# A change to a kernel

A Trainium2 kernel in Tile. Each change is traced through the code before it is run; then its result is given, and at the end why.

## The inputs

From the reference program:

~~~python
kernel_name = 'mk_adaln_d2_jaxref_r8_197e6f'
~~~

The reference program's inputs, by name, type and shape:

~~~text
L0_attn_x: float32 [16, 256, 128]
L0_attn_Wqkv: float32 [128, 384]
L0_attn_bqkv: float32 [384]
L0_attn_Wout: float32 [128, 128]
L0_attn_bout: float32 [128]
L0_attn_rel_emb: float32 [511, 8]
L0_ffn_router_w: float32 [128, 16]
L0_ffn_router_b: float32 [16]
L0_ffn_gate_up_proj: float32 [16, 128, 256]
L0_ffn_gate_up_bias: float32 [16, 256]
L0_ffn_down_proj: float32 [16, 128, 128]
L0_ffn_down_bias: float32 [16, 128]
L0_c: float32 [16, 128]
L0_wmod: float32 [128, 768]
L1_attn_Wk: float32 [128, 1024]
L1_attn_Wv: float32 [128, 1024]
L1_attn_Wo: float32 [1024, 128]
L1_attn_gate: float32 [16, 2]
L1_attn_freqs: float32 [16, 64]
L1_ffn_W_r: float32 [128, 128]
L1_ffn_W_k: float32 [128, 128]
L1_ffn_W_v: float32 [128, 128]
L1_ffn_mu_r: float32 [128]
L1_ffn_mu_k: float32 [128]
L1_c: float32 [16, 128]
L1_wmod: float32 [128, 768]
~~~

## The kernel

This version passes the check below. Parts that the changes do not touch are left out, as marked.

~~~python
import math
import struct
from contextlib import ExitStack
import concourse.bass as bass
import concourse.tile as tile
from concourse import mybir
from concourse.bass import ts
from concourse.masks import make_identity
from concourse._compat import with_exitstack
F32 = mybir.dt.float32
AF = mybir.ActivationFunctionType
ALU = mybir.AluOpType
# ... lines 13 to 15 left out
P = 128
B, T, D = 16, 256, 128
NIT = T // P
NCH = B // 2
EPS = 1e-5
NH, DH = 16, 8
NU, NS = 2, 2
NR = NU * NS
ONES = 16
QSCALE = 1.0 / math.sqrt(DH)
ROUTED = (2, 7)
NE, TOPK = 16, 4
ALPHA, LIMIT = 1.702, 7.0
# ... lines 29 to 34 stand in the diff
TWO_PI_IN = 6.283185
PI_IN = 3.1415925
TWO_PI_HI = 6.28125
TWO_PI_LO = TWO_PI - TWO_PI_HI
@with_exitstack
def tile_adaln_two_layers(ctx: ExitStack, tc: tile.TileContext, a: dict, out: bass.AP):
    nc = tc.nc
    const = ctx.enter_context(tc.tile_pool(name="const", bufs=1))
    small = ctx.enter_context(tc.tile_pool(name="small", bufs=4))
    later_loads = []
    def load(name, shape, src, later=False):
        t = const.tile(shape, F32, tag=name, name=name)
        if later:
            later_loads.append(lambda: nc.sync.dma_start(t, src))
# ... lines 49 to 51 left out
    ident = const.tile([P, P], F32, tag="ident", name="ident")
# ... lines 53 to 58 left out
    half_pi = const.tile([P, 1], F32, tag="half_pi", name="half_pi")
# ... lines 60 to 96 left out
    for b in range(4, B, 2):
        later_loads.append(lambda b=b: (load_x(b), load_x(b + 1)))
    freqs = load("freqs", [P, NJ], a["freqs"], later=True)
    gates = const.tile([P, NJ, 2], F32, tag="gates", name="gates")
    by_parity = a["gate"].rearrange("(j two) c -> two j c", two=2)
    for i in range(2):
        later_loads.append(
            lambda i=i: nc.sync.dma_start(gates[i * 64 : (i + 1) * 64], by_parity[i].partition_broadcast(64))
        )
    wr_now = load("wr_now", [P, D], a["WrT"], later=True)
    wk_now = load("wk_now", [P, D], a["WkT"], later=True)
# ... lines 108 to 110 left out
    def gated(dst, src, pool, tag):
        shape = list(dst.shape)
        sign = pool.tile(shape, F32, tag=f"{tag}_sign", name=f"{tag}_sign")
        nc.vector.tensor_scalar(sign, src, 0.0, 2.0, ALU.is_ge, ALU.mult)
        size = pool.tile(shape, F32, tag=f"{tag}_size", name=f"{tag}_size")
# ... lines 116 to 121 stand in the diff
        half = pool.tile([P, B], F32, tag=f"silu_half{n}", name=f"silu_half{n}")
        nc.vector.tensor_scalar(half, c, 0.5, None, ALU.mult)
        sc = pool.tile([P, B], F32, tag=f"silu{n}", name=f"silu{n}")
        nc.scalar.activation(sc, c, AF.Tanh, scale=0.5)
        nc.vector.scalar_tensor_tensor(sc, sc, 1.0, half, ALU.add, ALU.mult)
        return sc
    def modulation(n, wmod, sc, ks, psum):
        pm = psum.tile([P, len(ks), B], F32, tag="m", name=f"pmod{n}_{ks[0]}")
        for i, k in enumerate(ks):
            nc.tensor.matmul(pm[:, i, :], wmod[:, ts(k, D)], sc, start=True, stop=True)
        nc.vector.tensor_copy(mod[n][:, ks[0] : ks[-1] + 1, :], pm)
        for k in (1, 4):
            if k in ks:
                nc.vector.tensor_scalar(mod[n][:, k, :], mod[n][:, k, :], 1.0, None, ALU.add)
    def figures(c, tag):
        stats = small.tile([P, 4, nc.vector.BN_STATS_DIM], F32, tag="stats", name=f"stats_{tag}_{c}")
        mv = small.tile([P, 4, nc.vector.BN_AGGR_DIM], F32, tag="mv", name=f"mv_{tag}_{c}")
# ... lines 139 to 142 left out
    def normalizer(c, mv, pool, tag):
# ... lines 144 to 146 left out
        off = pool.tile([P, 4], F32, tag=f"mean_{tag}", name=f"mean_{tag}_{c}")
# ... lines 148 to 150 left out
    def normed(c, scale_off, pool, tag, place="hn3"):
        rstd, off = scale_off
        hn = pool.tile([P, 4, D], F32, tag=place, name=f"hn_{tag}_{c}")
        for i in range(4):
            nc.scalar.activation(
# ... lines 156 to 158 left out
                bias=off[:, i : i + 1],
                scale=rstd[:, i : i + 1],
            )
        return hn
    def turned(c, hn, psum, tag):
        pt = psum.tile([P, 4, P], F32, tag="m", name=f"pln_{tag}_{c}")
        for i in range(4):
            nc.tensor.transpose(pt[:, i, :], hn[:, i, :], ident)
        return pt
    def modulated(c, pt, shift, scale, dsts):
        for k in range(2):
            b = 2 * c + k
            nc.scalar.activation(
                dsts[k],
                pt[:, 2 * k : 2 * k + 2, :].rearrange("p i t -> p (i t)"),
                AF.Identity,
                bias=mod[1][:, shift, b : b + 1],
                scale=mod[1][:, scale, b : b + 1],
# ... lines 177 to 183 stand in the diff
            for i in range(parts):
                later_loads.append(lambda i=i: nc.sync.dma_start(t[:, ts(i, n), :], src[:, ts(i, n), :]))
            return t
        w_gu = load_moe("w_gu", [P, NE, 2 * D], a["gate_up"].rearrange("e h f -> h e f"), 8)
        b_gu = load_moe("b_gu", [P, 2, NE], a["gate_up_b"], 1)
        w_dn = load_moe("w_dn", [P, NE, D], a["down"].rearrange("e i h -> i e h"), 4)
        logits = moe_in.tile([P, 4 * NCH, NE], F32, tag="logits", name="logits")
        scores_of = moe_in.tile([P, 4 * NCH, NE], F32, tag="scores", name="scores")
        score = [scores_of[:, 4 * c : 4 * c + 4, :] for c in range(NCH)]
        logit = [logits[:, 4 * c : 4 * c + 4, :] for c in range(NCH)]
        def route(c, rt):
            m = 4 * (c - ROUTED[ROUTED.index(c) - 1] if c != ROUTED[0] else c + 1)
            lg = logits[:, 4 * c + 4 - m : 4 * c + 4, :]
            shape = [P, m, NE]
            def tl(nm):
                return rt.tile([P, m, NE], F32, tag=f"rt_{nm}", name=f"rt_{nm}_{c}", bufs=2 if nm == "left" else None)
            def tl1(nm, k=0):
                return rt.tile([P, m], F32, tag=f"rt_{nm}", name=f"rt_{nm}_{c}_{k}")
            def wide(t):
                return t.unsqueeze(2).to_broadcast(shape)
            left, top = lg, None
            for k in range(TOPK):
# ... lines 206 to 209 left out
                at = tl("at")
                nc.vector.tensor_tensor(at, left, wide(most), ALU.is_equal)
                nc.vector.tensor_tensor(at, at, ramp.unsqueeze(1).to_broadcast(shape), ALU.mult)
                yield "late"
                first = tl1("first", k)
                nc.vector.tensor_reduce(first, at, AX.X, ALU.max)
                nc.vector.tensor_tensor(at, at, wide(first), ALU.is_equal)
                yield "late"
                rest = tl("left")
                nc.vector.scalar_tensor_tensor(rest, at, GONE, left, ALU.mult, ALU.add)
                left = rest
            yield "late"
# ... lines 222 to 224 left out
            nc.vector.tensor_tensor(e, lg, wide(top), ALU.subtract)
            nc.scalar.activation(e, e, AF.Exp)
            nc.vector.tensor_tensor(e, e, chosen, ALU.mult)
            yield "late"
            total = tl1("total")
            nc.vector.tensor_reduce(total, e, AX.X, ALU.add)
# ... lines 231 to 239 stand in the diff
            for i in range(4):
                nc.tensor.transpose(psc[:, i, :], score[c][:, i, :], ident)
            scTs[c] = cross.tile([NE, 2 * T], F32, tag="scT", name=f"scT_{c}")
            nc.scalar.activation(scTs[c], psc.rearrange("e i t -> e (i t)"), AF.Copy, scale=1.0 / ALPHA)
            rows_[c] = dram.tile([NE, 2 * T], F32, tag="rows", name=f"scores_{c}")
            nc.sync.dma_start(rows_[c], scTs[c])
        def widened(q):
            c, h = divmod(q, NE // SOME)
            wide[q] = wide_pool.tile([P, SOME, 2 * T], F32, tag="wide", name=f"wide_{q}")
            nc.sync.dma_start(wide[q], rows_[c][h * SOME : (h + 1) * SOME, :].partition_broadcast(P))
        with ExitStack() as scope:
            ap = scope.enter_context(tc.tile_pool(name="attn", bufs=2))
            ap1 = scope.enter_context(tc.tile_pool(name="attn1", bufs=1))
            rt = scope.enter_context(tc.tile_pool(name="route", bufs=2))
            p_m = scope.enter_context(tc.tile_pool(name="pa_m", bufs=8, space=bass.MemoryType.PSUM))
            scope.enter_context(tc.manual_schedule(engines=IN_ORDER | {ENG.SP}))
            home = {"psum": p_m}
            def bank(shape, nm):
                return home["psum"].tile(shape, F32, tag="m", name=nm)
            v_aug = [ap1.tile([P, 4, NH, 32], F32, tag=f"v_aug{i}", name=f"v_aug{i}") for i in range(2)]
            maxima = [ap1.tile([P, NIT, 32], F32, tag=f"maxima{i}", name=f"maxima{i}") for i in range(3)]
            SOON = B - 4
# ... lines 262 to 278 left out
            def rest_of_setup():
# ... lines 280 to 291 left out
                bias = ap1.tile([P, D], F32, tag="bias", name="bias")
# ... lines 293 to 298 left out
                for q in range(4):
                    yield "late"
                    gates, biases = ga[SOON if q == 3 else 0]
# ... lines 302 to 328 left out
            def with_maxima(n, mx):
                b, r = rounds[n]
                c, k = divmod(b, 2)
                turned = ap.tile([P, NIT, 32], F32, tag="turned", name=f"turned_{n}", bufs=3)
                nc.vector.transpose(turned.rearrange("p i t -> p (i t)"), mx.rearrange("p i t -> p (i t)"))
                row = qs[c][r].rearrange("(g x) k t -> x g k t", x=32)[ONES, :, k, :]
                row = row.rearrange("g (i m t) -> m g i t", i=NIT, m=4)
# ... lines 336 to 355 left out
            def values(n, e):
# ... lines 357 to 360 left out
                at = 256 * u + 16 * s
# ... lines 362 to 384 left out
                hn = cross.tile([P, 4, D], F32, tag="hn4", name=f"hn_{tag}_{c}")
# ... lines 386 to 403 left out
            def scaled(c, hn, shift, scale, dst, tag):
                pt = bank([P, 4, P], f"pln_{tag}_{c}")
                for i in range(4):
                    nc.tensor.transpose(pt[:, i, :], hn[:, i, :], ident)
                for k in range(2):
                    b = 2 * c + k
                    nc.scalar.activation(
# ... lines 411 to 413 left out
                        bias=mod[0][:, shift, b : b + 1],
                        scale=mod[0][:, scale, b : b + 1],
# ... lines 416 to 419 left out
            def projected(c, hT, of):
                n = of.stop - of.start
                h2 = hT[:, of, :].rearrange("p k t -> p (k t)")
                at = f"{c}_{of.start}"
                for u in range(NU):
# ... lines 425 to 435 left out
                    pk = bank([P, n, T], f"pk_{at}_{u}")
# ... lines 437 to 448 left out
                pv = bank([P, 2 * n, D], f"pv_{at}")
# ... lines 450 to 460 left out
            def project_first(k, hT):
# ... lines 462 to 467 left out
                rstd, off = (small.tile([P, NIT], F32, tag=f"{nm}_1", name=f"{nm}_a0_{k}") for nm in ("rstd", "off"))
# ... lines 469 to 472 left out
                hn = cross.tile([P, NIT, D], F32, tag="hn4", name=f"hn_a0_{k}")
# ... lines 474 to 480 left out
                pt = bank([P, NIT, P], f"pln_a0_{k}")
                for i in range(NIT):
                    nc.tensor.transpose(pt[:, i, :], hn[:, i, :], ident)
                nc.scalar.activation(
# ... lines 485 to 487 left out
                    bias=mod[0][:, 0, k : k + 1],
                    scale=mod[0][:, 1, k : k + 1],
                )
                yield from projected(0, hT, slice(k, k + 1))
            def attn_end(b):
                o = outs.pop(b)
                yield "end"
                pt = bank([P, NIT, NU, P], f"pot_{b}")
# ... lines 496 to 502 left out
                on = cross.tile([P, NIT, NH, DH], F32, tag="heads", name=f"heads_{b}")
# ... lines 504 to 514 left out
                py = bank([P, NIT, D], f"py_{b}")
# ... lines 516 to 544 left out
            tasks = []
# ... lines 546 to 573 left out
            for n in range(len(rounds) + LAG + 1):
# ... lines 575 to 587 left out
                if n > LAG:
                    values(n - LAG - 1, es.pop(n - LAG - 1))
                take_step("mid")
                take_step("end")
                take_step("take", True)
# ... lines 593 to 600 stand in the diff
                take_step("after", True)
                take_step("late")
                if n == 1:
                    filled(1, nc.gpsimd)
                    later_constants()
# ... lines 606 to 612 stand in the diff
            nc.sync.dma_start(t, src)
# ... lines 614 to 619 stand in the diff
            mp3 = scope.enter_context(tc.tile_pool(name="moe3", bufs=3))
# ... lines 621 to 629 stand in the diff
                c, e = divmod(n, NE)
                h2 = hT2[c].rearrange("p k t -> p (k t)")
                pg = p_g.tile([P, N], F32, tag="g", name=f"pg_{n}")
                nc.tensor.matmul(pg, w_gu[:, e, 0 : 2 * D : 2], h2, start=True, stop=True)
                pu = p_u.tile([P, N], F32, tag="u", name=f"pup_{n}")
                nc.tensor.matmul(pu, w_gu[:, e, 1 : 2 * D : 2], h2, start=True, stop=True)
                g = mp3.tile([P, N], F32, tag="g", name=f"g_{n}")
                nc.vector.tensor_scalar(g, pg, b_gu[:, 0, e : e + 1], LIMIT, ALU.add, ALU.min)
                u = mp3.tile([P, N], F32, tag="u", name=f"u_{n}", bufs=4)
                nc.scalar.activation(u, pu, AF.Identity, bias=b_gu[:, 1, e : e + 1])
                nc.scalar.activation(pg, g, AF.Silu, scale=ALPHA)
                nc.gpsimd.tensor_scalar(u, u, LIMIT, -LIMIT, ALU.min, ALU.max)
                work[n] = pg, u
            def act(n):
                c, e = divmod(n, NE)
                pg, u = work.pop(n)
                nc.vector.scalar_tensor_tensor(u, u, 1.0, pg, ALU.add, ALU.mult)
                nc.gpsimd.tensor_tensor(u, u, wide[n // SOME][:, n % SOME, :], ALU.mult)
# ... lines 648 to 662 left out
            def into_stream(c, o):
                pt = p_m.tile([P, 2, NIT, D], F32, tag="m", name=f"pmo_{c}")
                for k in range(2):
                    for i in range(NIT):
                        nc.tensor.transpose(pt[:, k, i, :], o[:, k, ts(i, P)], ident)
                for k in range(2):
                    b = 2 * c + k
                    nc.vector.tensor_tensor(x[b], pt[:, k], x[b], ALU.add)
            times = late.tile([P, T], F32, tag="v_first1", name="times")
            nc.gpsimd.iota(times, [[1, T]], base=0, channel_multiplier=0, allow_small_or_imprecise_dtypes=True)
            def prepare():
                cT1 = mp.tile([P, B], F32, tag="cT1", name="cT1", bufs=1)
                nc.sync.dma_start(cT1, a["c1T"])
                wmod1 = late.tile([P, 6 * D], F32, tag="phasor1", name="wmod1")
# ... lines 677 to 680 left out
                yield
                modulation(1, wmod1, sc1, tuple(range(6)), p_m)
                yield
                gated(gaT1, mod[1][:, 2, :], behind, "ga1")
                yield
# ... lines 686 to 692 stand in the diff
                    yield
                    turns = mp.tile([P, 2, T], F32, tag="turns", name=f"turns{p}", bufs=1)
                    nc.scalar.activation(turns, theta, AF.Copy, bias=ROUND, scale=1.0 / TWO_PI)
                    yield
                    nc.scalar.activation(turns, turns, AF.Copy, bias=-ROUND)
                    yield
                    for part in (TWO_PI_HI, TWO_PI_LO):
                        nc.vector.scalar_tensor_tensor(theta, turns, -part, theta, ALU.mult, ALU.add)
# ... lines 701 to 713 stand in the diff
                    nc.scalar.activation(t, w, AF.Copy, scale=rest)
# ... lines 715 to 729 stand in the diff
            def first_steps():
                flat = hTs[0].rearrange("p k t -> p (k t)")
                for n in range(2):
                    another(late)
                    yield
                    yield from past_others()
                    pv = p_m.tile([P, 2, T], F32, tag="m", name=f"pv1_{n}")
                    nc.tensor.matmul(pv, w_v1[:, ts(n, P)], flat, start=True, stop=True)
                    v = late.tile([P, 2, T], F32, tag=f"v_first{n}", name=f"v_{n}")
                    nc.scalar.copy(v, pv)
                    firsts[n] = {"v": v}
                    yield
                    yield from past_others()
                    pk = p_m.tile([P, 2, T], F32, tag="m", name=f"pk1_{n}")
                    nc.tensor.matmul(pk, w_k1[:, ts(n, P)], flat, start=True, stop=True)
                    whole = mp.tile([P, 2, T], F32, tag="turns", name=f"whole_{n}", bufs=1)
                    nc.scalar.activation(whole, pk, AF.Copy, bias=ROUND)
                    off = whole
                    nc.vector.scalar_tensor_tensor(off, whole, ROUND, pk, ALU.subtract, ALU.subtract)
                    cs = phasor[n]
                    yield
                    nc.scalar.activation(cs[:, 1, :, 1:], off, AF.Sin, scale=-TWO_PI_IN)
                    yield
                    nc.scalar.activation(off, off, AF.Abs)
                    yield
                    nc.scalar.activation(cs[:, 0, :, 1:], off, AF.Sin, bias=half_pi, scale=-TWO_PI_IN)
                w = firsts[0]
                v2 = w["v"].unsqueeze(1).to_broadcast(both)
                for nm, bind in (
                    ("pos", rotor[:, 0, :, :].unsqueeze(2).to_broadcast(both)),
                    ("assoc", phasor[0][:, :, :, 0:T]),
                ):
                    w[nm] = late.tile(both, F32, tag=f"bound_first_{nm}", name=f"bound_{nm}_0")
                    for s in range(2):
                        yield
                        yield
                        nc.gpsimd.tensor_tensor(w[nm][:, s], v2[:, s], bind[:, s], ALU.mult)
            hTs, figs, hns = {}, {}, {}
# ... lines 768 to 774 stand in the diff
                nc.scalar.activation(cos, sin, AF.Abs)
                nc.scalar.activation(cos, cos, AF.Sin, bias=half_pi, scale=-1.0)
                nc.scalar.activation(sin, sin, AF.Sin)
            both = [P, 2, 2, T]
            firsts = {}
            phasor = []
            def another(pool):
                i = len(phasor)
                phasor.append(pool.tile([P, 2, 2, T + 1], F32, tag=f"phasor{i}", name=f"phasor{i}"))
# ... lines 784 to 789 stand in the diff
            home.update(psum=p_m)
            def last_end():
                c = NCH - 1
                for place in attn_end(2 * c + 1):
                    yield
                    if place != "end":
                        yield
                mv = figures(c, "f0")
                yield
                f = normalizer(c, mv, small, "f0")
                yield
                yield
                hn = normed(c, f, lp, "f0")
                yield
                scaled(c, hn, 3, 4, hT2[c], "f0")
                yield
                yield
                pl = routed(c)
# ... lines 808 to 822 stand in the diff
                    gate_up(n)
                if 1 <= n <= total:
                    act(n - 1)
                if 3 <= n <= total + 2:
                    down(n - 3)
                c, e = divmod(n, NE)
                if e == 2 and c:
                    o = chunk_end1(c - 1)
                if e == 3 and 1 <= c < NCH:
                    into_stream(c - 1, o)
                if e == 5 and c:
                    mv = figures(c - 1, "a1")
                if e == 7 and c:
# ... lines 836 to 849 stand in the diff
        p_mem, p_keep, ps_m, p_out, p_x = (
            scope.enter_context(tc.tile_pool(name=nm, bufs=n, space=bass.MemoryType.PSUM))
            for nm, n in (("ph_mem", 1), ("ph_keep", 1), ("ph_m", 2), ("ph_out", 1), ("ph_x", 2))
        )
        scope.enter_context(tc.manual_schedule(engines=IN_ORDER))
        two_ones = struct.unpack("<f", struct.pack("<I", 0x3F803F80))[0]
        keep_words = p_keep.tile([P, 4, T // 2], F32, tag="keep", name="keep")
        nc.vector.memset(keep_words, two_ones)
        nc.vector.memset(keep_words[:, :, 0:1], 1.0)
# ... lines 859 to 865 stand in the diff
            pk = ps_m.tile([P, 2 * T], F32, tag="m", name=f"pk1_{n}")
            pv = ps_m.tile([P, 2 * T], F32, tag="m", name=f"pv1_{n}")
            whole = hp.tile([P, 2 * T], F32, tag="whole", name=f"whole_{n}")
            v = hp.tile([P, 2, T], F32, tag="v", name=f"v_{n}")
            def keys():
                nc.tensor.matmul(pk, w_k1[:, ts(j, P)], hT, start=True, stop=True)
                nc.scalar.activation(whole, pk, AF.Copy, bias=ROUND)
            def values():
                nc.tensor.matmul(pv, w_v1[:, ts(j, P)], hT, start=True, stop=True)
                nc.scalar.copy(v.rearrange("p k t -> p (k t)"), pv)
            keys()
            values()
            work[n] = {"pk": pk, "whole": whole, "v": v}
        def phases(n):
            w = work[n]
            off = hp.tile([P, 2, T], F32, tag="off", name=f"off_{n}")
            flat = off.rearrange("p k t -> p (k t)")
            nc.vector.scalar_tensor_tensor(flat, w["whole"], ROUND, w["pk"], ALU.subtract, ALU.subtract)
            w["off"] = off
        def cosines(n):
            off = work[n]["off"]
            cs = phasor[n % 3]
# ... lines 888 to 892 left out
        def binders(n):
            w = work[n]
            v2 = w["v"].unsqueeze(1).to_broadcast(both)
            for nm, bind in (("pos", rot(n)), ("assoc", phasor[n % 3][:, :, :, 0:T])):
                w[nm] = hp.tile(both, F32, tag=f"bound_{nm}", name=f"bound_{nm}_{n}")
                nc.gpsimd.tensor_tensor(w[nm], v2, bind, ALU.mult)
        def summed(n, nm, dst):
            nc.vector.tensor_tensor_scan(
                dst.rearrange("p s k t -> p (s k t)"),
                keep.rearrange("p s t -> p (s t)"),
                work[n][nm].rearrange("p s k t -> p (s k t)"),
                0.0,
                ALU.mult,
                ALU.add,
            )
        def out_project(n, i, w, m):
            c, j = steps[n]
            if c not in pos:
                pos[c] = p_out.tile([P, 2 * T], F32, tag="out", name=f"pout_{c}")
            for k in range(2):
                nc.tensor.matmul(
                    pos[c],
# ... lines 915 to 921 stand in the diff
            o = hp.tile([P, 2, T], F32, tag="oT3", name=f"oT3_{c}")
            for k in range(2):
                b = 2 * c + k
                nc.scalar.activation(o[:, k, :], po[:, ts(k, T)], AF.Identity, scale=gaT1[:, b : b + 1])
            return o
        def with_tokens_first(c, o, nm, home=None):
            pool, tag = home or (p_x, "m")
            pt = pool.tile([P, 2, NIT, D], F32, tag=tag, name=f"{nm}_{c}")
            for k in range(2):
                for i in range(NIT):
                    nc.tensor.transpose(pt[:, k, i, :], o[:, k, ts(i, P)], ident)
            return pt
        def into_stream(b, pt):
            for i in range(NIT):
                nc.vector.scalar_tensor_tensor(
                    x[b][:, i, :], pt[:, i, :], inv_sqrt_t[:, i : i + 1], x[b][:, i, :], ALU.mult, ALU.add
                )
# ... lines 939 to 943 left out
        mix = {}
        def mixed(c, w_now, w_before, nm, p=None):
            hz = shifted[c % 2]
            if p is None:
                p = p_x.tile([P, 2, T], F32, tag="m", name=f"{nm}_{c}")
            nc.tensor.matmul(p, w_now, hz[:, :, 1:], start=True, stop=False)
            nc.tensor.matmul(p, w_before, hz[:, :, 0:T], start=False, stop=True)
            mix[c] = p
        def mix_means(c, pool=hp):
            total, less = (pool.tile([P, 4], F32, tag=f"{nm}_f1", name=f"{nm}_f1_{c}") for nm in ("total", "less"))
            unused = hp.tile([P, D], F32, tag="unused", name=f"unused_{c}", bufs=1)
            for i in range(4):
                nc.scalar.activation(unused, x[2 * c + i // 2][:, i % 2, :], AF.Copy, accum_out=total[:, i : i + 1])
            nc.scalar.activation(less, total, AF.Copy, scale=-1.0 / D)
            mix[c] = unused, less
        def mix_figures(c, pool=hp):
            unused, less = mix[c]
            off = pool.tile([P, 4], F32, tag="off_f1", name=f"off_f1_{c}")
            for i in range(4):
                nc.scalar.activation(
                    unused,
                    x[2 * c + i // 2][:, i % 2, :],
                    AF.Square,
                    bias=less[:, i : i + 1],
                    accum_out=off[:, i : i + 1],
                )
            nc.scalar.activation(off, off, AF.Copy, bias=EPS, scale=1.0 / D)
            mix[c] = less, off
        def mix_spread(c, pool=hp):
            less, off = mix[c]
            rstd = pool.tile([P, 4], F32, tag="rstd_f1", name=f"rstd_f1_{c}")
            nc.gpsimd.tensor_tensor(rstd, off, neg_half4, ALU.pow)
            nc.gpsimd.tensor_tensor(less, less, rstd, ALU.mult)
            mix[c] = rstd, less
        def mix_norm(c):
            mix[c] = normed(c, mix[c], hp, "f1", "hn_f1")
        def mix_tokens(c):
            hz = shifted[c % 2]
            modulated(c, mix[c], 3, 4, [hz[:, k, 1:] for k in range(2)])
        def mix_squares(c):
            ka = hp.tile([P, 2, T], F32, tag="ka", name=f"ka_{c}")
            nc.scalar.activation(ka, mix[c], AF.Relu)
            nc.scalar.activation(ka, ka, AF.Square)
            mix[c, "ka"] = ka
        def mix_sigmoid(c):
            r = hp.tile([P, 2, T], F32, tag="r", name=f"r_{c}")
            nc.scalar.activation(r, mix[c], AF.Tanh, scale=0.5)
            for k in range(2):
                half = gbT1[:, 2 * c + k : 2 * c + k + 1]
                nc.scalar.activation(r[:, k, :], r[:, k, :], AF.Identity, bias=half, scale=half)
            mix[c, "r"] = r
        def mix_values(c, pv=None):
            if pv is None:
                pv = p_x.tile([P, 2, T], F32, tag="m", name=f"pv2_{c}")
            nc.tensor.matmul(pv, w_v, mix.pop((c, "ka")), start=True, stop=True)
            mix[c] = pv
        def mix_gated(c, k):
            pv, r = mix[c], mix[c, "r"]
            nc.vector.tensor_tensor(r[:, k, :], pv[:, k, :], r[:, k, :], ALU.mult)
        def mix_out(b, pt):
            nc.vector.tensor_tensor(x[b], pt, x[b], ALU.add)
            nc.sync.dma_start(out[b].rearrange("(i p) d -> p i d", p=P), x[b])
        def last_half(b, o, psum):
# ... lines 1007 to 1012 left out
            pt = bank("pho")
# ... lines 1014 to 1022 left out
            rstd, off = tile_("rstd", (P, NIT)), tile_("off", (P, NIT))
# ... lines 1024 to 1036 left out
            nc.scalar.activation(
# ... lines 1038 to 1040 left out
                bias=mod[1][:, 3, b : b + 1],
                scale=mod[1][:, 4, b : b + 1],
            )
            yield
            pk, pr = bank("pk2", (P, T)), None
            nc.tensor.matmul(pk, wk_now, hz[:, 1:], start=True, stop=False)
            nc.tensor.matmul(pk, wk_before, hz[:, 0:T], start=False, stop=True)
            ka = tile_("ka")
            nc.scalar.activation(ka, pk, AF.Relu)
            nc.scalar.activation(ka, ka, AF.Square)
            pr = bank("pr2", (P, T))
            nc.tensor.matmul(pr, wr_now, hz[:, 1:], start=True, stop=False)
            nc.tensor.matmul(pr, wr_before, hz[:, 0:T], start=False, stop=True)
            yield
            r = tile_("r")
            nc.scalar.activation(r, pr, AF.Tanh, scale=0.5)
            nc.scalar.activation(r, r, AF.Identity, bias=gbT1[:, b : b + 1], scale=gbT1[:, b : b + 1])
            pv = bank("pv2", (P, T))
            nc.tensor.matmul(pv, w_v, ka, start=True, stop=True)
            nc.vector.tensor_tensor(r, pv, r, ALU.mult)
            yield
            py = bank("py2")
            for i in range(NIT):
                nc.tensor.transpose(py[:, i, :], r[:, ts(i, P)], ident)
# ... lines 1065 to 1089 stand in the diff
                m_assoc = hp.tile(both, F32, tag="sum_assoc", name=f"sum_assoc_{n}", bufs=3)
                work[n]["m"] = m_assoc
                if n:
                    summed(n, "assoc", m_assoc)
                summed(n, "pos", mem)
                if n and n + 2 <= last:
                    phases(n + 2)
                nc.vector.tensor_tensor(m_pos, mem, rot(n), ALU.mult)
                if n == 0:
                    summed(n, "assoc", m_assoc)
            if 1 <= n <= last + 1:
                m = work.pop(n - 1)["m"]
                nc.gpsimd.tensor_tensor(m, m, phasor[(n - 1) % 3][:, :, :, 1:], ALU.mult)
            if n + 1 <= last:
                binders(n + 1)
            if 1 <= n <= last + 1:
# ... lines 1106 to 1117 stand in the diff
                cosines(n + 2)
            if n < last:
# ... lines 1120 to 1127 stand in the diff
                    nc.vector.tensor_tensor(x[b], pt[:, k], x[b], ALU.add)
            if n == 3:
                mix_means(NCH - 1, fp)
            if n == 4:
                mix_figures(NCH - 1, fp)
# ... lines 1133 to 1158 stand in the diff
        for part in range(6):
            for half in halves:
                next(half)
            if part == 0:
                mixed(gone, wr_now, wr_before, "pr2", left[:, 0])
                mix_sigmoid(gone)
                mix_values(gone, left[:, 1])
            if part == 1:
                for k in range(2):
                    mix_gated(gone, k)
                py = with_tokens_first(gone, mix.pop((gone, "r")), "py2", (p_out, "out"))
            if part == 2:
                for k in range(2):
                    mix_out(2 * gone + k, py[:, k])
# ... lines 1173 to 1246 left out
~~~

## The check

Each version is built for the chip and then run in the instruction-level simulator with its race detector on. The run must end, and the outputs must be finite and agree with the reference within bounds. A version can fail by a data race, a semaphore race, a deadlock, NaN or inf, wrong values, a read of memory that it has not written, or a refusal by the build. The simulator fills memory that was never written with NaN and refuses most reads of bytes that still belong to an earlier tile. Tile gives a tile its slot at its first write; tiles of one tag take their slots in the order in which the code first writes them, while other ready work may be reordered; a deadlock over slots is found when the kernel is built.

## Change 1, to the kernel above

~~~diff
--- before.py
+++ after.py
@@ -29,6 +29,8 @@
 GONE = -3.0e38
 HD = 1024
 NJ = HD // P
+AHEAD = NCH - 1
+PARTS = [NJ - 1 if c < AHEAD else NJ for c in range(NCH)]
 PHASE = 10.0
 ROUND = 12582912.0
 TWO_PI = 2.0 * math.pi
@@ -116,6 +118,7 @@
         nc.vector.scalar_tensor_tensor(size, sign, 1.0, src, ALU.subtract, ALU.mult)
         nc.vector.tensor_scalar(size, size, 0.25, None, ALU.max)
         nc.vector.scalar_tensor_tensor(dst, sign, 1.0, size, ALU.subtract, ALU.mult)
+    hT2 = [const.tile([P, 2, T], F32, tag=f"hT2_{c}", name=f"hT2_{c}") for c in range(NCH)]
     mod = [const.tile([P, 6, B], F32, tag=f"mod{n}", name=f"mod{n}") for n in range(2)]
     gbT0, gaT1, gbT1 = (const.tile([P, B], F32, tag=nm, name=nm) for nm in ("gbT0", "gaT1", "gbT1"))
     def silu(n, c, pool):
@@ -177,7 +180,6 @@
             )
     with ExitStack() as moe_scope:
         moe_in = moe_scope.enter_context(tc.tile_pool(name="moe_in", bufs=1))
-        hT2 = [moe_in.tile([P, 2, T], F32, tag=f"hT2_{c}", name=f"hT2_{c}") for c in range(NCH)]
         def load_moe(name, shape, src, parts):
             t = moe_in.tile(shape, F32, tag=name, name=name)
             n = shape[1] // parts
@@ -231,9 +233,9 @@
             nc.vector.reciprocal(total, total)
             nc.vector.tensor_tensor(scores_of[:, 4 * c + 4 - m : 4 * c + 4, :], e, wide(total), ALU.mult)
         cross = moe_scope.enter_context(tc.tile_pool(name="cross", bufs=2))
-        wide_pool = moe_scope.enter_context(tc.tile_pool(name="wide", bufs=3))
+        wide_pool = moe_scope.enter_context(tc.tile_pool(name="wide", bufs=4))
         dram = moe_scope.enter_context(tc.tile_pool(name="moe_dram", bufs=2, space=bass.MemoryType.DRAM))
-        SOME = 4
+        SOME = 2
         scTs, rows_, wide = {}, {}, {}
         def spread_scores(c, psum):
             psc = psum.tile([NE, 4, P], F32, tag="m", name=f"psc_{c}")
@@ -593,8 +595,8 @@
                 if later_loads:
                     later_loads.pop(0)()
                 if n == len(rounds) - 1:
-                    widened(0)
-                    widened(1)
+                    for q in range(3):
+                        widened(q)
                 if n < LAG:
                     for place in ("mid", "end", "take"):
                         take_step(place)
@@ -606,7 +608,7 @@
             take_step("take", True)
         setup_pool.__exit__(None, None, None)
         late = ctx.enter_context(tc.tile_pool(name="late", bufs=1, side="right"))
-        lp = ctx.enter_context(tc.tile_pool(name="norm1", bufs=2, side="right"))
+        lp = ctx.enter_context(tc.tile_pool(name="norm1", bufs=1, side="right"))
         fp = ctx.enter_context(tc.tile_pool(name="figures1", bufs=NCH, side="right"))
         def load_late(name, shape, src):
             t = late.tile(shape, F32, tag=name, name=name)
@@ -614,6 +616,7 @@
             return t
         w_k1 = load_late("w_k1", [P, HD], a["Wk"])
         w_v1 = load_late("w_v1", [P, HD], a["Wv"])
+        w_last = load_late("w_last", [P, D], a["Wo"][HD - P :, :])
         w_assoc = load_late("w_assoc", [P, NJ, D], a["Wo"].rearrange("(j p) f -> p j f", p=P))
         with ExitStack() as scope:
             mp = scope.enter_context(tc.tile_pool(name="moe", bufs=2))
@@ -621,9 +624,13 @@
             behind = scope.enter_context(tc.tile_pool(name="behind", bufs=1))
             p_g, p_u, p_acc, p_m = (
                 scope.enter_context(tc.tile_pool(name=nm, bufs=n, space=bass.MemoryType.PSUM))
-                for nm, n in (("pe_g", 3), ("pe_u", 2), ("pe_acc", 2), ("pe_m", 1))
+                for nm, n in (("pe_g", 3), ("pe_u", 2), ("pe_acc", 1), ("pe_m", 1))
             )
+            p_sum = scope.enter_context(tc.tile_pool(name="pe_sum", bufs=1, space=bass.MemoryType.PSUM))
             scope.enter_context(tc.manual_schedule(engines=IN_ORDER))
+            sums = p_sum.tile([P, 2, T], F32, tag="sum", name="sums")
+            nc.vector.memset(sums[:, 0, 0:1], 1.0)
+            keep_all, row = sums[:, 0, 0:1].to_broadcast([P, T]), sums[:, 1, :]
             N = 2 * T
             accs, work = {}, {}
             def gate_up(n):
@@ -686,7 +693,7 @@
                 gated(gbT1, mod[1][:, 5, :], behind, "gb1")
                 nc.vector.tensor_scalar(gbT1, gbT1, 0.5, None, ALU.mult)
                 yield
-                for p in range(NJ // 2):
+                def angles(p):
                     theta = mp.tile([P, 2, T], F32, tag="theta", name=f"theta{p}", bufs=1)
                     for k in range(2):
                         nc.scalar.activation(theta[:, k, :], times, AF.Copy, scale=freqs[:, 2 * p + k : 2 * p + k + 1])
@@ -701,13 +708,18 @@
                         yield
                     nc.vector.tensor_scalar(rotor[:, 2 * p : 2 * p + 2, 1, :], theta, PI_IN, -PI_IN, ALU.min, ALU.max)
                     yield
+                yield from angles(NJ // 2 - 1)
+                for h in range(2):
+                    nc.scalar.activation(w_k1[:, ts(h, 512)], w_k1[:, ts(h, 512)], AF.Copy, scale=PHASE / TWO_PI)
+                    yield
+                turn_rotor(NJ - 1)
+                yield
+                for p in range(NJ // 2 - 1):
+                    yield from angles(p)
                 for j in range(NJ):
                     for w, i in ((w_pos, 0), (w_assoc, 1)):
                         nc.scalar.activation(w[:, j, :], w_assoc[:, j, :], AF.Copy, scale=gates[:, j, i : i + 1])
                         yield
-                for h in range(2):
-                    nc.scalar.activation(w_k1[:, ts(h, 512)], w_k1[:, ts(h, 512)], AF.Copy, scale=PHASE / TWO_PI)
-                    yield
                 for w, mu, rest, t in ((wr_now, mu_r, rest_r, wr_before), (wk_now, mu_k, rest_k, wk_before)):
                     nc.gpsimd.tensor_scalar(rest, mu, -1.0, 1.0, ALU.mult, ALU.add)
                     yield
@@ -715,15 +727,60 @@
                     yield
                     nc.scalar.activation(w, w, AF.Copy, scale=mu)
                     yield
-                tokens(0)
-                yield
-                pt = turned(0, hns.pop(0), p_m, "a1")
-                yield
-                into_tokens(0, pt)
-                for j in range(NJ):
-                    yield
+                for j in range(NJ - 1):
                     turn_rotor(j)
+                    yield
                 yield from first_steps()
+            def part_ahead(c):
+                j = NJ - 1
+                tokens(c)
+                yield
+                yield
+                into_tokens(c, turned(c, hns.pop(c), p_m, "a1"))
+                yield
+                flat = hTs[c].rearrange("p k t -> p (k t)")
+                v = cross.tile([P, 2, T], F32, tag="o", name=f"v_ahead_{c}")
+                pv = p_m.tile([P, 2, T], F32, tag="m", name=f"pv0_{c}")
+                nc.tensor.matmul(pv, w_v1[:, ts(j, P)], flat, start=True, stop=True)
+                nc.scalar.copy(v, pv)
+                bound = {}
+                def bind(nm, k, s, by):
+                    t = cross.tile([P, T], F32, tag=("heads", "y")[s], name=f"bound_ahead_{nm}_{c}_{k}_{s}")
+                    nc.gpsimd.tensor_tensor(t, v[:, k, :], by, ALU.mult)
+                    bound[nm, k, s] = t
+                def read(nm, k, s, i, probe):
+                    dst = totals[c][:, k, :]
+                    nc.vector.tensor_tensor_scan(row, keep_all, bound.pop((nm, k, s)), 0.0, ALU.mult, ALU.add)
+                    first = i == 0 and s == 0
+                    nc.vector.scalar_tensor_tensor(
+                        dst if first else row, row, gates[:, j, i : i + 1], probe, ALU.mult, ALU.mult
+                    )
+                    if not first:
+                        nc.vector.tensor_tensor(dst, row, dst, ALU.add)
+                cs = late.tile([P, 2, 2, T + 1], F32, tag="phasor1", name=f"phasor_ahead_{c}")
+                nc.gpsimd.memset(cs[:, :, :, 0:1], 0.0)
+                pieces = [
+                    ("pos", k, s, 0, rotor[:, j, s, :], rotor[:, j, s, :]) for k in range(2) for s in range(2)
+                ] + [("assoc", k, s, 1, cs[:, s, k, 0:T], cs[:, s, k, 1:]) for k in range(2) for s in range(2)]
+                many = 2 if c == AHEAD - 1 else 1
+                def go(i):
+                    for q in pieces[max(i - 1, 0) * many : i * many]:
+                        read(*q[:4], q[5])
+                    for q in pieces[i * many : (i + 1) * many]:
+                        bind(*q[:3], q[4])
+                for i in range(8 // many + 1):
+                    yield
+                    if i == 0:
+                        pk = p_m.tile([P, 2, T], F32, tag="m", name=f"pk0_{c}")
+                        nc.tensor.matmul(pk, w_k1[:, ts(j, P)], flat, start=True, stop=True)
+                        off = cross.tile([P, 2, T], F32, tag="hn4", name=f"off_ahead_{c}")
+                        nc.scalar.activation(off, pk, AF.Copy, bias=ROUND)
+                        nc.vector.scalar_tensor_tensor(off, off, ROUND, pk, ALU.subtract, ALU.subtract)
+                    if i == 1:
+                        nc.scalar.activation(cs[:, 1, :, 1:], off, AF.Sin, scale=-TWO_PI_IN)
+                        nc.scalar.activation(off, off, AF.Abs)
+                        nc.scalar.activation(cs[:, 0, :, 1:], off, AF.Sin, bias=half_pi, scale=-TWO_PI_IN)
+                    go(i)
             def past_others():
                 while at["step"] % NE in (3, 7):
                     yield
@@ -768,7 +825,7 @@
             def tokens(c):
                 hns[c] = normed(c, figs.pop(c), lp, "a1")
             def into_tokens(c, pt):
-                hTs[c] = lp.tile([P, 2, T], F32, tag="hT3", name=f"hT3_{c}")
+                hTs[c] = hT2[c]
                 modulated(c, pt, 0, 1, [hTs[c][:, k, :] for k in range(2)])
             def turn_rotor(j):
                 cos, sin = rotor[:, j, 0, :], rotor[:, j, 1, :]
@@ -784,6 +841,7 @@
                 nc.gpsimd.memset(phasor[i][:, :, :, 0:1], 0.0)
             rotor = late.tile([P, NJ, 2, T + 1], F32, tag="rotor", name="rotor")[:, :, :, 0:T]
             w_pos = late.tile([P, NJ, D], F32, tag="w_pos", name="w_pos")
+            totals = [late.tile([P, 2, T], F32, tag=f"total{c}", name=f"total{c}") for c in range(AHEAD)]
             rest_r, rest_k = (late.tile([P, 1], F32, tag=f"rest_{n}", name=f"rest_{n}") for n in "rk")
             wr_before, wk_before = (late.tile([P, D], F32, tag=f"w{n}_before", name=f"w{n}_before") for n in "rk")
             ready = prepare()
@@ -808,15 +866,9 @@
                 yield
                 with_bias(c, pl)
                 yield from route(c, behind)
-            tasks.append([None, last_end(), 1])
-            def go_on():
-                for t in tasks[:1]:
-                    try:
-                        next(t[1])
-                    except StopIteration:
-                        tasks.remove(t)
+            last_steps = last_end()
             total = NCH * NE
-            at = {}
+            at, ahead = {}, []
             for n in range(total + 4):
                 at["step"] = n
                 if n < total:
@@ -836,14 +888,18 @@
                     figs[c - 1] = normalizer(c - 1, mv, fp, "a1")
                 if e == 7 and 1 <= c < NCH - 1:
                     spread_scores(c + 1, p_m)
-                if n % SOME == 0 and n + 2 * SOME < total:
-                    widened(n // SOME + 2)
-                if n >= 1:
-                    go_on()
-                if n > 2 * NE:
+                if n % SOME == 0 and n + 3 * SOME < total:
+                    widened(n // SOME + 3)
+                if n > 6:
+                    next(last_steps, None)
+                if n > 0:
                     next(ready, None)
+                if e == 8 and 1 <= c <= AHEAD:
+                    ahead.append(part_ahead(c - 1))
+                for steps_ in ahead:
+                    next(steps_, None)
                 if n == total:
-                    assert next(ready, None) is None
+                    assert all(next(t, None) is None for t in [ready, last_steps, *ahead])
     with ExitStack() as scope:
         hp = scope.enter_context(tc.tile_pool(name="holo", bufs=2))
         hp1 = scope.enter_context(tc.tile_pool(name="holo1", bufs=1))
@@ -859,7 +915,7 @@
         keep = keep_words.bitcast(mybir.dt.bfloat16)
         another(hp1)
         pos, work = {}, firsts
-        steps = [(c, j) for c in range(NCH) for j in range(NJ)]
+        steps = [(c, j) for c in range(NCH) for j in range(PARTS[c])]
         def projected(n):
             c, j = steps[n]
             hT = hTs[c].rearrange("p k t -> p (k t)")
@@ -915,7 +971,11 @@
                     w[:, j, :],
                     m[:, k, :, :].rearrange("p k t -> p (k t)"),
                     start=(j == 0 and i == 0 and k == 0),
-                    stop=(j == NJ - 1 and i == (n < len(steps) - 1) and k == 1),
+                    stop=(j == PARTS[c] - 1 and i == (n < len(steps) - 1) and k == 1),
+                )
+            if i == 0 and j == 1 and c < AHEAD:
+                nc.tensor.matmul(
+                    pos[c], w_last, totals[c].rearrange("p k t -> p (k t)"), start=False, stop=False
                 )
         def gated_out(c):
             po = pos.pop(c)
@@ -1065,25 +1125,24 @@
             mix_out(b, py)
             yield
         last = len(steps) - 1
+        begin = [sum(PARTS[:c]) for c in range(NCH)]
         for n in range(last + 2):
-            c, j = divmod(n, NJ)
-            now = c - 1 if 1 <= c <= NCH - 1 and j >= 2 else None
-            mixing = now is not None
-            gone = c - 2 if c >= 2 else None
+            c, j = steps[n] if n <= last else (NCH, 0)
+            place = {n - begin[m + 1]: m for m in (c - 2, c - 1) if 0 <= m < NCH - 1 and n <= last}
             if n + 2 <= last:
                 projected(n + 2)
             if n == 0:
                 pt = with_tokens_first(NCH - 1, o, "pmo")
             if j == 1 and c:
                 pho = with_tokens_first(c - 1, o, "pho")
-            if j == 4 and c + 1 < NCH:
+            if j == 4 and AHEAD <= c + 1 < NCH:
                 into_tokens(c + 1, pt_tokens)
-            if gone is not None and j == 1:
-                mix_sigmoid(gone)
-            if mixing and j == 5:
-                mix_norm(now)
-            if mixing and j == 6:
-                mix_tokens(now)
+            if 9 in place:
+                mix_sigmoid(place[9])
+            if 5 in place:
+                mix_norm(place[5])
+            if 6 in place:
+                mix_tokens(place[6])
             if n <= last:
                 mem = p_mem.tile(both, F32, tag="mem", name=f"mem_{n}")
                 m_pos = hp.tile(both, F32, tag="m_pos", name=f"m_pos_{n}")
@@ -1106,12 +1165,12 @@
                 out_project(n - 1, 1, w_assoc, m)
                 if n == last + 1:
                     out_project(last, 0, w_pos, m_pos)
-            if mixing and j == 7:
-                mixed(now, wk_now, wk_before, "pk2")
-            if gone is not None and j == 0 and n < last:
-                mixed(gone, wr_now, wr_before, "pr2")
-            if gone is not None and j == 1:
-                mix_values(gone)
+            if 7 in place:
+                mixed(place[7], wk_now, wk_before, "pk2")
+            if 8 in place:
+                mixed(place[8], wr_now, wr_before, "pr2")
+            if 9 in place:
+                mix_values(place[9])
             if n + 2 <= last:
                 if n == 0:
                     phases(n + 2)
@@ -1120,8 +1179,8 @@
                 out_project(n, 0, w_pos, m_pos)
             if j == 0 and c:
                 o = gated_out(c - 1)
-            if mixing and j == 7:
-                mix_squares(now)
+            if 7 in place:
+                mix_squares(place[7])
             if n == 0:
                 for k in range(2):
                     b = 2 * (NCH - 1) + k
@@ -1133,26 +1192,29 @@
             if n == 5:
                 mix_spread(NCH - 1, fp)
                 figs[NCH - 1] = mix.pop(NCH - 1)
-            if j in (1, 2) and c:
-                into_stream(2 * (c - 1) + j - 1, pho[:, j - 1])
-            if j == 1 and c + 1 < NCH and n > 1 or n == 2:
+            if j == 1 and c:
+                for k in range(2):
+                    into_stream(2 * (c - 1) + k, pho[:, k])
+            if j == 1 and AHEAD <= c + 1 < NCH:
                 tokens(c + 1)
-            if mixing and j == 2:
-                mix_means(now)
-            if j == 3 and c + 1 < NCH:
+            if 2 in place:
+                mix_means(place[2])
+            if j == 3 and AHEAD <= c + 1 < NCH:
                 pt_tokens = turned(c + 1, hns.pop(c + 1), p_x, "a1")
-            if mixing and j == 3:
-                mix_figures(now)
-            if gone is not None and j in (3, 4):
-                mix_gated(gone, j - 3)
-            if mixing and j == 4:
-                mix_spread(now)
-            if mixing and j == 5:
-                mix[now] = turned(now, mix[now], p_x, "f1")
-            if gone is not None and j == 5:
-                py = with_tokens_first(gone, mix.pop((gone, "r")), "py2")
-            if gone is not None and j in (6, 7):
-                mix_out(2 * gone + j - 6, py[:, j - 6])
+            if 3 in place:
+                mix_figures(place[3])
+            for k in range(2):
+                if 10 + k in place:
+                    mix_gated(place[10 + k], k)
+            if 4 in place:
+                mix_spread(place[4])
+            if 11 in place:
+                py = with_tokens_first(place[11], mix.pop((place[11], "r")), "py2")
+            if 5 in place:
+                mix[place[5]] = turned(place[5], mix[place[5]], p_x, "f1")
+            for k in range(2):
+                if 12 + k in place:
+                    mix_out(2 * place[12 + k] + k, py[:, k])
         gone = NCH - 2
         left = p_mem.tile(both, F32, tag="mem", name="left")
         halves = [last_half(2 * (NCH - 1) + k, o, (p_x, ps_m)[k]) for k in range(2)]
~~~

### Trace

1. The diff in order.
 - Constants: AHEAD = 7, PARTS = [7]*7 + [8].
 - hT2, eight [P,2,T] tiles, moves from moe_in to const.
 - wide pool 3 → 4 buffers, SOME 4 → 2.
 - widened(0..2) before the MoE loop; lp bufs 2 → 1.
 - New w_last in late.
 - pe_acc 2 → 1, new pe_sum pool with one tile `sums`.
 - prepare() reordered, tokens(0) removed from it, new generator part_ahead.
 - hTs[c] becomes hT2[c]; totals[0..6] in late, tags total0..6.
 - Task driver: last_steps for n > 6, ready for n > 0, part_ahead(c-1) started at e == 8.
 - holo: steps from PARTS, one extra matmul with w_last, the `place` map, tokens only for c+1 >= 7.

2. PSUM banks in the MoE scope: 3 + 2 + 1 + 1 + 1 = 8. `sums` is [P,2,256] F32, 2048 bytes, one bank. This fits exactly.

3. Operands of read(). The scan takes keep_all (PSUM) and the bound tile (SBUF), output `row` in PSUM as fp32. The scalar_tensor_tensor takes row (PSUM) and probe (SBUF), scalar in SBUF. The add takes row and dst. Each has at most one PSUM tensor input, as the PSUM page of the Trainium skill requires. The only GpSimd operands are v, rotor or cs, and t, all SBUF. keep_all is written by the memset to 1.0 at column 0 of half 0, while row is half 1, so it survives. Legal.

4. wide ring. SOME = 2 gives 64 pieces, 4 slots. Pieces 0..2 are issued first; n = 0 issues 3, n = 2 issues 4, whose slot held piece 0, used by act(0) and act(1). act(1) is traced at n = 2, before widened(4). At the end, n + 6 < 128 gives n = 120 and piece 63. widened(q) needs rows_[c] with c = q//8: piece 8 is issued at n = 10, and spread_scores(2) at n = 23 precedes pieces 16 and up at n = 26. Closed.

5. Is hT2[c] overwritten while gate_up still reads it? part_ahead(c) starts at n = 16(c+1)+8, and into_tokens comes at its third advance, n = 16(c+1)+10. gate_up of chunk c ended at n = 16c+15. For c = 0: last read at n = 15, write at n = 26. For c = 6: 111 and 122. Tile sees the write-after-read within one tile. Closed.

6. Early inputs of part_ahead(0), n = 24 on. figs[0] is set at n = 23 (e == 7, c == 1). The rotor for j = 7 comes from angles(3) and turn_rotor(7): 4 printed yields, 6, 2, then the turn, about n = 13 plus any yields in the unprinted lines 677 to 680 (four lines). w_k1 is scaled in the same stretch. Both come before the pk matmul at n = 28. Closed.

7. End of part_ahead(6): many = 2, the range has 5 trips. Advances: n = 120 tokens, 121 empty, 122 into_tokens, 123 v and cs memset, 124..128 for i = 0..4. It finishes at n = 128. The assert cannot detect leftovers of part_ahead, since a bare yield also returns None, but here nothing is left over.

8. Tags in late, bufs=1. Users of "phasor1": wmod1 (prepare's start), `cs = late.tile([P, 2, 2, T + 1], F32, tag="phasor1", ...)` in each part_ahead, and `another(late)` on its second call, whose tag is f"phasor{i}" with i = 1. Question: does the lasting phasor[1] get the slot only after the last phasor_ahead?

9. Counting prepare's advances, with h for the unprinted yields of lines 677 to 680. Up to gb1: 4 + h. angles(3): yields after theta, turns, the rounding, two parts, the clamp = 6, total 10. w_k1: 2, total 12. turn_rotor(7): 1, total 13. Three more angles: 18, total 31. Gated weights: 8*2 = 16, total 47. wr and wk: 3*2 = 6, total 53. turn_rotor(0..6): 7, total 60. first_steps n = 0: two yields, then three, total 65, plus a few from past_others at steps with n % 16 in (3, 7).

10. A ready advance is made at every n from 1. The second `another(late)` is therefore traced at about n = 66 + h plus a few, that is, in the high sixties or seventies. With h of four and four waits it is still n = 74.

11. part_ahead(c) reaches its cs memset at n = 16(c+1)+11: c = 0..6 gives 27, 43, 59, 75, 91, 107, 123. phasor_ahead_4, _5 and _6 at 91, 107 and 123 certainly come after phasor[1]'s first write. The old code had ready start at n > 32 and no other user of the tag after wmod1; the new code interleaves them.

12. Who still uses phasor[1] after n = 91? In holo, `phasor[n % 3][:, :, :, 0:T]` in binders(1), traced at step 0, and `nc.gpsimd.tensor_tensor(m, m, phasor[(n - 1) % 3][:, :, :, 1:], ALU.mult)` at step 2, both GpSimd. Its release depends on all its accessors, these included.

13. Does the slot wait close into a cycle? `nc.gpsimd.memset(cs[:, :, :, 0:1], 0.0)` for phasor_ahead_4 is the first write and needs the one slot. The slot is freed after GpSimd's binders(1) in holo. The scope runs under manual_schedule(engines=IN_ORDER); the members of IN_ORDER are unprinted. If Pool is among them, the memset blocks the instruction it waits for. Even with Pool free, the later phases(4)/cosines(4) on phasor[1] follow ScalarE and VectorE work of holo, which sits behind part_ahead(4)'s Sin into cs. The cycle stands either way.

14. Other reused tags. "v_first1": times is last read by angles(2), advance 31 + h, before v_first1 is made near n = 69. cross tags "o", "heads", "y", "hn4" have two buffers and short lives. Closed.

15. holo: 49 + 8 = 57 steps; begin[7] = 49. `place` reaches 13 for chunk m at n = begin[m+1]+13, for m = 5 that is 55 ≤ 56. The w_last matmul falls at j = 1, i = 0, inside the group. Values are consistent. The SBUF total cannot be formed from the printed lines.

16. Weighing: banks, operands, wide ring and hT2 reuse close. The single "phasor1" slot is held by the long-lived phasor[1] from about n = 70, while three later phasor_ahead tiles demand it before its last readers. That is fixed by trace order on every schedule, so the forecast is a slot deadlock, found at build.

Verdict before the run: it deadlocks (chance of passing: 7 in 100).

### Result

The version deadlocked.

~~~text
DeadlockException: Deadlock detected!
Tile wide_41_6316 (needed by I-6317, InstDMACopy from kernel.py::251) is waiting for a slot of tag 'wide' of pool 'wide' (bufs=4); all of that tag's slots are held by wide_37_6141, wide_38_6189, wide_39_6238, wide_40_6274.
Tile phasor_ahead_3_6301 (needed by I-6302, InstMemset from kernel.py::761) is waiting for a slot of tag 'phasor1' of pool 'late' (bufs=1); all of that tag's slots are held by phasor1_6144.
If the tiles on a line above must be live at the same time, raise bufs= for their tag or give some of them another tag.
  line 1305, in kernel: with _tile.TileContext(nc) as tc:
~~~

## Trying a fix

Steps 8 to 13 found it: phasor1_6144, the lasting phasor[1], holds the one 'phasor1' slot when phasor_ahead_3_6301 wants it for I-6302. The stuck GpSimd memset leaves wide_37 to wide_40 in use, so wide_41_6316 waits too. phasor_ahead needs its own slot.

~~~diff
--- before.py
+++ after.py
@@ -758,5 +758,5 @@
                     if not first:
                         nc.vector.tensor_tensor(dst, row, dst, ALU.add)
-                cs = late.tile([P, 2, 2, T + 1], F32, tag="phasor1", name=f"phasor_ahead_{c}")
+                cs = late.tile([P, 2, 2, T + 1], F32, tag="phasor_ahead", name=f"phasor_ahead_{c}")
                 nc.gpsimd.memset(cs[:, :, :, 0:1], 0.0)
                 pieces = [
@@ -811,15 +811,4 @@
                     yield
                     nc.scalar.activation(cs[:, 0, :, 1:], off, AF.Sin, bias=half_pi, scale=-TWO_PI_IN)
-                w = firsts[0]
-                v2 = w["v"].unsqueeze(1).to_broadcast(both)
-                for nm, bind in (
-                    ("pos", rotor[:, 0, :, :].unsqueeze(2).to_broadcast(both)),
-                    ("assoc", phasor[0][:, :, :, 0:T]),
-                ):
-                    w[nm] = late.tile(both, F32, tag=f"bound_first_{nm}", name=f"bound_{nm}_0")
-                    for s in range(2):
-                        yield
-                        yield
-                        nc.gpsimd.tensor_tensor(w[nm][:, s], v2[:, s], bind[:, s], ALU.mult)
             hTs, figs, hns = {}, {}, {}
             def tokens(c):
@@ -1127,4 +1116,5 @@
         last = len(steps) - 1
         begin = [sum(PARTS[:c]) for c in range(NCH)]
+        binders(0)
         for n in range(last + 2):
             c, j = steps[n] if n <= last else (NCH, 0)
~~~

Each phasor_ahead tile now follows only its predecessor, whose last read is traced seven steps earlier. The new slot takes 4112 bytes before padding; moving the first binding to binders(0) drops two late tiles of 4096 bytes, so late shrinks. The existing two-buffer bound tags of holo take that binding, and its inputs stay live. Chunks 4 to 6 and the holo schedule have not yet been reached, so a hidden slot fault or wrong value remains possible. Chance of passing: 77 in 100.

The patched version passed the check.

The patched version passes, though it was not run on a chip. The separate tag cures the fault. `binders(0)` moves the first binding out of the MoE loop, so that `late` shrinks; no run shows that this was needed. It calls `rot`, whose definition is left out, so only the run that passed shows that it binds the same values. "The stuck GpSimd memset leaves wide_37 to wide_40 in use" is likely rather than shown, because it guesses at the left-out members of `IN_ORDER`.

## Why change 1 failed

The deciding rule is that a slot returns only after all accessors of its tile. The `late` pool has one buffer per tag, so `phasor_ahead_3` cannot be written until `phasor[1]` is released, and the holo loop, which comes later in the code, still uses `phasor[1]`.

The kernel before the change gave `phasor1` to `wmod1` and then for good to `phasor[1]`, with no later claimant.

On a chip. The build stops while the instructions are being ordered, so no program exists and nothing reaches a chip.

The trace in hindsight. The forecast was right, and steps 8 to 12 with the in-order half of step 13 decided it by the true cause.

Step 16, "three later phasor_ahead tiles demand it": there are four, 3 to 6. The first to block is `phasor_ahead_3`, at n = 75, which step 10's own bound of n = 74 already allowed.

Step 14, "times is last read by angles(2), advance 31 + h": `times` is read before the first yield of `angles(2)`, at advance 26 + h. The check closes all the same.

Steps 9 and 10 rested on left-out yields; the tile numbers settle the doubt: `phasor1_6144` comes three numbers after `wide_37_6141`, which is issued at n = 68, so `phasor[1]` is made in that step. Step 13, "The slot is freed after GpSimd's binders(1) in holo", names too early a point: `phasor[(n - 1) % 3]` reads `phasor[1]` as late as n = 56. The same step counts `phases(4)` among the uses of `phasor[1]`, but `phases` writes only `off`. It left the members of `IN_ORDER` open; the stuck `wide_41` makes an in-order GpSimd likely. No run tests the cycle that it claims with Pool free.

To carry over. When new tiles reuse a tag, list every tile of that tag in the order of first writes, generator steps included, and check for each new tile, with the buffers that the tag has, that the tile whose slot it takes can finish all its accesses without waiting for the new one.
